# Rescheduling of the four-tile DLRM tower: gram/embedding interleave, tile-ahead transposes, pair moves, and the PSUM and embedding-buffer guards

A Trainium2 kernel in raw Bass, reviewed for correctness before it was run.

## The reference

~~~python
import numpy as np
import jax
import jax.numpy as jnp
def _softmax(x, axis=-1):
    return jax.nn.softmax(x, axis=axis)
def _gelu(x):
    return jax.nn.gelu(x, approximate=True)
def _silu(x):
    return jax.nn.silu(x)
def _sigmoid(x):
    return jax.nn.sigmoid(x)
def _layernorm(x, axis=-1, eps=1e-05):
    m = jnp.mean(x, axis=axis, keepdims=True)
    v = jnp.var(x, axis=axis, keepdims=True)
    return (x - m) / jnp.sqrt(v + eps)
def _scatter_add(tgt, idx, src, axis=0):
    return tgt.at[idx].add(src)
def _segment_sum(src, seg, n):
    return jax.ops.segment_sum(src, seg, n)
kernel_name = 'mk_dlrm_tower_d1_rec_r8_9e8956'
def setup_inputs(seed: int=0):
    np.random.seed(seed)
    _w = jnp.asarray
    def _rec_inputs():
        import jax
        import jax.numpy as jnp
        _tk = jax.random.key(seed)
        dense_ctx = jax.random.normal(jax.random.fold_in(_tk, 190), (512, 16), jnp.float32)
        ids = jnp.stack([jax.random.randint(jax.random.fold_in(_tk, 200 + f), (512,), 0, v, jnp.int32) for f, v in enumerate([1000, 1000, 125000, 1250, 1000, 12500, 1250, 1250, 1000, 12500, 1000, 1250, 1250, 1250, 1000, 1000, 1000, 1000, 12500, 12500, 1000, 1250, 1250, 1250, 12500, 12500, 1000])], axis=1)
        tbl_0 = 0.05 * jax.random.normal(jax.random.fold_in(_tk, 500 + 0), (1000, 128), jnp.float32)
        tbl_1 = 0.05 * jax.random.normal(jax.random.fold_in(_tk, 500 + 1), (1000, 128), jnp.float32)
        tbl_2 = 0.05 * jax.random.normal(jax.random.fold_in(_tk, 500 + 2), (125000, 128), jnp.float32)
        tbl_3 = 0.05 * jax.random.normal(jax.random.fold_in(_tk, 500 + 3), (1250, 128), jnp.float32)
        tbl_4 = 0.05 * jax.random.normal(jax.random.fold_in(_tk, 500 + 4), (1000, 128), jnp.float32)
        tbl_5 = 0.05 * jax.random.normal(jax.random.fold_in(_tk, 500 + 5), (12500, 128), jnp.float32)
        tbl_6 = 0.05 * jax.random.normal(jax.random.fold_in(_tk, 500 + 6), (1250, 128), jnp.float32)
        tbl_7 = 0.05 * jax.random.normal(jax.random.fold_in(_tk, 500 + 7), (1250, 128), jnp.float32)
        tbl_8 = 0.05 * jax.random.normal(jax.random.fold_in(_tk, 500 + 8), (1000, 128), jnp.float32)
        tbl_9 = 0.05 * jax.random.normal(jax.random.fold_in(_tk, 500 + 9), (12500, 128), jnp.float32)
        tbl_10 = 0.05 * jax.random.normal(jax.random.fold_in(_tk, 500 + 10), (1000, 128), jnp.float32)
        tbl_11 = 0.05 * jax.random.normal(jax.random.fold_in(_tk, 500 + 11), (1250, 128), jnp.float32)
        tbl_12 = 0.05 * jax.random.normal(jax.random.fold_in(_tk, 500 + 12), (1250, 128), jnp.float32)
        tbl_13 = 0.05 * jax.random.normal(jax.random.fold_in(_tk, 500 + 13), (1250, 128), jnp.float32)
        tbl_14 = 0.05 * jax.random.normal(jax.random.fold_in(_tk, 500 + 14), (1000, 128), jnp.float32)
        tbl_15 = 0.05 * jax.random.normal(jax.random.fold_in(_tk, 500 + 15), (1000, 128), jnp.float32)
        tbl_16 = 0.05 * jax.random.normal(jax.random.fold_in(_tk, 500 + 16), (1000, 128), jnp.float32)
        tbl_17 = 0.05 * jax.random.normal(jax.random.fold_in(_tk, 500 + 17), (1000, 128), jnp.float32)
        tbl_18 = 0.05 * jax.random.normal(jax.random.fold_in(_tk, 500 + 18), (12500, 128), jnp.float32)
        tbl_19 = 0.05 * jax.random.normal(jax.random.fold_in(_tk, 500 + 19), (12500, 128), jnp.float32)
        tbl_20 = 0.05 * jax.random.normal(jax.random.fold_in(_tk, 500 + 20), (1000, 128), jnp.float32)
        tbl_21 = 0.05 * jax.random.normal(jax.random.fold_in(_tk, 500 + 21), (1250, 128), jnp.float32)
        tbl_22 = 0.05 * jax.random.normal(jax.random.fold_in(_tk, 500 + 22), (1250, 128), jnp.float32)
        tbl_23 = 0.05 * jax.random.normal(jax.random.fold_in(_tk, 500 + 23), (1250, 128), jnp.float32)
        tbl_24 = 0.05 * jax.random.normal(jax.random.fold_in(_tk, 500 + 24), (12500, 128), jnp.float32)
        tbl_25 = 0.05 * jax.random.normal(jax.random.fold_in(_tk, 500 + 25), (12500, 128), jnp.float32)
        tbl_26 = 0.05 * jax.random.normal(jax.random.fold_in(_tk, 500 + 26), (1000, 128), jnp.float32)
        _rk = jax.random.fold_in(_tk, 7)
        W_top1 = 0.0161733 * jax.random.normal(jax.random.fold_in(_tk, 801), (3823, 512), jnp.float32)
        W_top2 = 0.0441942 * jax.random.normal(jax.random.fold_in(_tk, 802), (512, 256), jnp.float32)
        W_top3 = 0.0625 * jax.random.normal(jax.random.fold_in(_tk, 803), (256, 1), jnp.float32)
        b_top1 = jnp.zeros((512,), jnp.float32)
        b_top2 = jnp.zeros((256,), jnp.float32)
        return (dense_ctx, ids, tbl_0, tbl_1, tbl_2, tbl_3, tbl_4, tbl_5, tbl_6, tbl_7, tbl_8, tbl_9, tbl_10, tbl_11, tbl_12, tbl_13, tbl_14, tbl_15, tbl_16, tbl_17, tbl_18, tbl_19, tbl_20, tbl_21, tbl_22, tbl_23, tbl_24, tbl_25, tbl_26, W_top1, b_top1, W_top2, b_top2, W_top3)
    dense_ctx, ids, tbl_0, tbl_1, tbl_2, tbl_3, tbl_4, tbl_5, tbl_6, tbl_7, tbl_8, tbl_9, tbl_10, tbl_11, tbl_12, tbl_13, tbl_14, tbl_15, tbl_16, tbl_17, tbl_18, tbl_19, tbl_20, tbl_21, tbl_22, tbl_23, tbl_24, tbl_25, tbl_26, W_top1, b_top1, W_top2, b_top2, W_top3 = _rec_inputs()
    def _L0_rec_setup():
        import jax, jax.numpy as jnp
        import numpy as np
        NUM_FEATURES = 27
        FEATURE_DIM = 128
        BATCH = 2048
        _TRIU_I, _TRIU_J = np.triu_indices(NUM_FEATURES, k=1)
        key = jax.random.key(seed)
        embeddings = jax.random.normal(key, (BATCH, NUM_FEATURES, FEATURE_DIM), dtype=jnp.float32)
        return {'embeddings': embeddings}
    _L0_rec_all = _L0_rec_setup()
    _L0_rec_in = {k: v for k, v in _L0_rec_all.items() if k in ()}
    del _L0_rec_all
    return {'dense_ctx': dense_ctx, 'ids': ids, 'tbl_0': tbl_0, 'tbl_1': tbl_1, 'tbl_2': tbl_2, 'tbl_3': tbl_3, 'tbl_4': tbl_4, 'tbl_5': tbl_5, 'tbl_6': tbl_6, 'tbl_7': tbl_7, 'tbl_8': tbl_8, 'tbl_9': tbl_9, 'tbl_10': tbl_10, 'tbl_11': tbl_11, 'tbl_12': tbl_12, 'tbl_13': tbl_13, 'tbl_14': tbl_14, 'tbl_15': tbl_15, 'tbl_16': tbl_16, 'tbl_17': tbl_17, 'tbl_18': tbl_18, 'tbl_19': tbl_19, 'tbl_20': tbl_20, 'tbl_21': tbl_21, 'tbl_22': tbl_22, 'tbl_23': tbl_23, 'tbl_24': tbl_24, 'tbl_25': tbl_25, 'tbl_26': tbl_26, 'W_top1': W_top1, 'b_top1': b_top1, 'W_top2': W_top2, 'b_top2': b_top2, 'W_top3': W_top3}
def reference(dense_ctx, ids, tbl_0, tbl_1, tbl_2, tbl_3, tbl_4, tbl_5, tbl_6, tbl_7, tbl_8, tbl_9, tbl_10, tbl_11, tbl_12, tbl_13, tbl_14, tbl_15, tbl_16, tbl_17, tbl_18, tbl_19, tbl_20, tbl_21, tbl_22, tbl_23, tbl_24, tbl_25, tbl_26, W_top1, b_top1, W_top2, b_top2, W_top3):
    import jax
    import jax.numpy as jnp
    def _L0_rec_ref(embeddings):
        import jax, jax.numpy as jnp
        import numpy as np
        NUM_FEATURES = 27
        FEATURE_DIM = 128
        BATCH = 2048
        _TRIU_I, _TRIU_J = np.triu_indices(NUM_FEATURES, k=1)
        B = embeddings.shape[0]
        interactions = jnp.einsum('bfd,bgd->bfg', embeddings, embeddings)
        flat_interactions = interactions[:, _TRIU_I, _TRIU_J]
        flat_embeddings = embeddings.reshape(B, -1)
        return jnp.concatenate([flat_embeddings, flat_interactions], axis=1)
    e = jnp.stack([tbl_0[ids[:, 0]], tbl_1[ids[:, 1]], tbl_2[ids[:, 2]], tbl_3[ids[:, 3]], tbl_4[ids[:, 4]], tbl_5[ids[:, 5]], tbl_6[ids[:, 6]], tbl_7[ids[:, 7]], tbl_8[ids[:, 8]], tbl_9[ids[:, 9]], tbl_10[ids[:, 10]], tbl_11[ids[:, 11]], tbl_12[ids[:, 12]], tbl_13[ids[:, 13]], tbl_14[ids[:, 14]], tbl_15[ids[:, 15]], tbl_16[ids[:, 16]], tbl_17[ids[:, 17]], tbl_18[ids[:, 18]], tbl_19[ids[:, 19]], tbl_20[ids[:, 20]], tbl_21[ids[:, 21]], tbl_22[ids[:, 22]], tbl_23[ids[:, 23]], tbl_24[ids[:, 24]], tbl_25[ids[:, 25]], tbl_26[ids[:, 26]]], axis=1)
    z = _L0_rec_ref(e)
    z = z.reshape(z.shape[0], -1)
    h = jnp.concatenate([z, dense_ctx], axis=1)
    h = jnp.maximum(h @ W_top1 + b_top1, 0.0)
    h = jnp.maximum(h @ W_top2 + b_top2, 0.0)
    y = h @ W_top3
    return y
_drawn_inputs = setup_inputs
def setup_inputs(seed=0):
    import zlib
    import numpy as np
    out = dict(_drawn_inputs(seed))
    spreads = {'b_top1': (0.0, 0.1), 'b_top2': (0.0, 0.1)}
    factors = {}
    for name, (base, spread) in spreads.items():
        noise = np.random.default_rng([zlib.crc32(name.encode()), seed]).standard_normal(out[name].shape)
        drawn = base * np.exp(spread * noise) if base else spread * noise
        out[name] = jnp.asarray(drawn.astype(out[name].dtype))
    for name, factor in factors.items():
        out[name] = (out[name] * factor).astype(out[name].dtype)
    return out
~~~

## The kernel before

This version passed the check below.

~~~python
import concourse.bass as bass
from concourse import mybir
from contextlib import ExitStack
def dlrm_tower(nc, dense_ctx, ids, tables, W_top1, b_top1, W_top2, b_top2, W_top3, y_out):
    f32, f32r, i32 = mybir.dt.float32, mybir.dt.float32r, mybir.dt.int32
    ALU = mybir.AluOpType
    ACT = mybir.ActivationFunctionType
    P = 128
    B, F = ids.shape
    D = tables[0].shape[1]
    CTX = dense_ctx.shape[1]
    H1, H2 = W_top2.shape
    NT = B // P
    QF = 4
    NQ = -(-F // QF)
    RING = 14
    SPG = 4
    ROWS = P // SPG
    NG = P // SPG
    GP = 8
    PG = NG // GP
    FM = F + F % 2
    GM = SPG * FM
    GSTEP = 256
    CI = -(-(F + 1) // 4)
    CTX_AT = 3 * ROWS
    PER_DMA = 2
    STAGE_A, STAGE_Y = 10, 6
    STAGE = STAGE_A + STAGE_Y
    PAIR0 = F * D
    CTX0 = PAIR0 + F * (F - 1) // 2
    HC = H1 // P
    MC = H2 // P
    assert B == NT * P and D == P and CTX < ROWS and H1 == 512 and H2 == 256 and F == 4 * CI - 1 and F <= ROWS
    assert STAGE_Y * H1 <= NG * GM
    def pair_row(f):
        return PAIR0 + f * (F - 1) - f * (f - 1) // 2
    def place(f):
        return divmod(f, CI)
    def quad_features(q):
        return range(QF * q, min(QF * q + QF, F))
    ctx = ExitStack()
    with ctx:
        sizes = [("w_hi", F * H1), ("w_lo", F * H1), ("e", 2 * P * ROWS), ("wp", 2 * CI * H1), ("x", 2 * CI * P),
                 ("y", NG * GM), ("stage_a", STAGE_A * H1), ("w2", HC * H2), ("rows", RING * D), ("ident", P),
                 ("ids_sb", NT * F), ("ctx_sb", NT * CTX), ("b2", 8), ("w3", 8)]
        home, end = {}, -(-nc.sbuf_base // 32) * 32
        for name, n in sizes:
            home[name] = end
            end += -(-4 * n // 32) * 32
        def sb(name, shape, dt, at=None):
            return nc.alloc_sbuf_tensor_at(name, shape, dt, offset=home[name] if at is None else at)
        def sem(name):
            return ctx.enter_context(nc.semaphore(name))
        w_hi = sb("w_hi", [P, F, H1], f32r)
        w_lo = sb("w_lo", [P, F, H1], f32r)
        e = sb("e", [P, 2, P, ROWS], f32r)
        wp = sb("wp", [P, 2, CI, H1], f32r)
        w_pairs = sb("w_pairs", [P, CI, H1], f32, at=home["wp"] + 4 * CI * H1)
        x = sb("x", [P, 2, CI, P], f32r)
        x_hi, x_lo = x[:, 0, :, :], x[:, 1, :, :]
        y = sb("y", [P, NG * GM], f32)
        y_groups = y[:, :].rearrange("p (g m) -> p g m", m=GM)
        h1 = y[:, 0:H1]
        stage_y = y[:, 0:STAGE_Y * H1].rearrange("p (s n) -> p s n", n=H1)
        stage_a = sb("stage_a", [P, STAGE_A * H1], f32)
        x_full = stage_a[:, 0:CI * P].rearrange("p (c b) -> p c b", c=CI)
        h1T = stage_a[:, 2 * H1:3 * H1].rearrange("p (c b) -> p c b", c=HC)
        h2T = stage_a[:, 3 * H1:3 * H1 + MC * P].rearrange("p (m b) -> p m b", m=MC)
        y_row = stage_a[0:1, 4 * H1:4 * H1 + P]
        stage_s = stage_a[:, :].rearrange("p (s n) -> p s n", n=H1)
        w2 = sb("w2", [P, HC, H2], f32)
        rows = sb("rows", [P, RING, D], f32)
        ident = sb("ident", [P, P], f32)
        ids_sb = sb("ids_sb", [P, NT, F], i32)
        ctx_sb = sb("ctx_sb", [P, NT, CTX], f32)
        b2 = sb("b2", [P, MC], f32)
        w3 = sb("w3", [P, MC], f32)
        h1_ps = [ctx.enter_context(nc.psum_tensor(f"h1_ps{i}", [P, H1], f32)) for i in range(2)]
        tp_ps = [ctx.enter_context(nc.psum_tensor(f"tp_ps{i}", [P, QF, P], f32)) for i in range(2)]
        gram_ps = ctx.enter_context(nc.psum_tensor("gram_ps", [P, 4 * 512], f32))
        h1T_ps = [gram_ps[:, 512 * i:512 * i + HC // 2 * P] for i in range(2)]
        h2T_ps = [gram_ps[:, 512 * m:512 * m + P] for m in range(MC)]
        y_ps = gram_ps[0:1, 512 * MC:512 * MC + P]
        ids0_loaded = sem("ids0_loaded")
        ids_loaded = sem("ids_loaded")
        ctx_loaded = sem("ctx_loaded")
        ident_zeroed = sem("ident_zeroed")
        ident_ready = sem("ident_ready")
        pads_ready = sem("pads_ready")
        rows_landed = [sem(f"rows_landed{i}") for i in range(RING)]
        w_landed = [sem(f"w_landed{i}") for i in range(STAGE // PER_DMA)]
        pairs_zeroed = sem("pairs_zeroed")
        pairs_loaded = sem("pairs_loaded")
        w_hi_ready = sem("w_hi_ready")
        w_lo_ready = sem("w_lo_ready")
        small_loaded = sem("small_loaded")
        transposed = sem("transposed")
        e_hi_ready = sem("e_hi_ready")
        e_lo_ready = sem("e_lo_ready")
        gram_done = sem("gram_done")
        e_used = sem("e_used")
        half_a_ready = sem("half_a_ready")
        y_sum_ready = sem("y_sum_ready")
        x_zeroed = sem("x_zeroed")
        x_act_moved = sem("x_act_moved")
        x_dve_moved = sem("x_dve_moved")
        x_hi_ready = sem("x_hi_ready")
        x_lo_ready = sem("x_lo_ready")
        wp_hi_ready = sem("wp_hi_ready")
        wp_lo_ready = sem("wp_lo_ready")
        h1_done = sem("h1_done")
        h1_ready = sem("h1_ready")
        h1_transposed = sem("h1_transposed")
        h1T_dve_ready = sem("h1T_dve_ready")
        h1T_act_ready = sem("h1T_act_ready")
        h2_done = sem("h2_done")
        h2_act_ready = sem("h2_act_ready")
        h2_dve_ready = sem("h2_dve_ready")
        y_done = sem("y_done")
        y_ready = sem("y_ready")
        y_stored = sem("y_stored")
        def features(part, f0, f1):
            return e[:, part, :, f0:f1].rearrange("p b f -> p f b")
        def stage(c, n=1):
            s = c % STAGE
            return stage_s[:, s:s + n, :] if s < STAGE_A else stage_y[:, s - STAGE_A:s - STAGE_A + n, :]
        def w_sem(c):
            return w_landed[c % STAGE // PER_DMA]
        def w_count(c):
            return 16 * (c // STAGE + 1)
        def gram_view(part, b):
            banks = gram_ps[:, part % 2 * PG * GSTEP:(part % 2 + 1) * PG * GSTEP]
            return banks.rearrange("p (g m) -> p g m", m=GSTEP)[:, :, b * GM:(b + 1) * GM]
        def moves(half, s):
            gs = slice(half * NG // 2, (half + 1) * NG // 2)
            for q in range(4):
                n = min(CI, F - CI * q)
                to = x_full[ROWS * q:ROWS * q + F, 0:n, :].rearrange("p c (g s) -> p c g s", s=SPG)
                at = s * FM + CI * q
                yield to[:, :, gs, s], y_groups[ROWS * s:ROWS * s + F, gs, at:at + n].rearrange("p g c -> p c g")
        def pair_weight_loads():
            for f in range(F - 1):
                q, c = place(f)
                yield w_pairs[ROWS * q + f + 1:ROWS * q + F, c, :], W_top1[pair_row(f):pair_row(f) + F - 1 - f, :]
            for q in range(4):
                f = 0
                while f < min(CI * (q + 1), F) - 1:
                    g0, g1 = max(CI * q, f + 1), min(CI * (q + 1), F)
                    c = place(g0)[1]
                    at = pair_row(f) + g0 - f - 1
                    if f + 1 < g0 and f + 2 < CI * q + 1:
                        step = pair_row(f + 1) - pair_row(f) - 1
                        src = W_top1[at:at + 2 * step, :].rearrange("(a c) n -> a c n", a=2)[:, 0:g1 - g0, :]
                        yield w_pairs[ROWS * q + f:ROWS * q + f + 2, c:c + g1 - g0, :], src
                        f += 2
                    else:
                        src = W_top1[at:at + g1 - g0, :].rearrange("(a c) n -> a c n", a=1)
                        yield w_pairs[ROWS * q + f:ROWS * q + f + 1, c:c + g1 - g0, :], src
                        f += 1
            yield w_pairs[CTX_AT:CTX_AT + CTX, CI - 1, :], W_top1[CTX0:CTX0 + CTX, :]
            yield w_pairs[CTX_AT + CTX:CTX_AT + CTX + 1, CI - 1, :], b_top1.rearrange("(a n) -> a n", a=1)
        X_RUNS = [(P, 0, 3), (P, 3, CI - 1), (CTX_AT, CI - 1, CI)]
        NR = len(X_RUNS)
        def run_of(part, run):
            partitions, c0, c1 = run
            return part[0:partitions, c0:c1, :]
        N_PAIR_LOADS = len(list(pair_weight_loads()))
        block = ctx.enter_context(nc.Block())
        @block.sync
        def _(sp):
            ids_v = ids.rearrange("(t p) f -> p t f", p=P)
            sp.dma_start(ids_sb[:, 0, :], ids_v[:, 0, :]).then_inc(ids0_loaded, 16)
            for c in range(0, F, PER_DMA):
                n = min(PER_DMA, F - c)
                if c >= STAGE:
                    sp.wait_ge(w_lo_ready, c + n - STAGE)
                if c >= 6:
                    sp.wait_ge(rows_landed[(c - 6) % RING], 16 * ((c - 6) // RING + 1))
                sp.dma_start(stage(c, n),
                             W_top1[c * D:(c + n) * D, :].rearrange("(c p) n -> p c n", p=P)).then_inc(w_sem(c), 16)
                if c == 0:
                    sp.dma_start(ids_sb[:, 1:NT, :], ids_v[:, 1:NT, :]).then_inc(ids_loaded, 16)
                    sp.dma_start(ctx_sb[:, :, :], dense_ctx.rearrange("(t p) f -> p t f", p=P)).then_inc(ctx_loaded, 16)
            sp.wait_ge(pairs_zeroed, 1)
            for dst, src in pair_weight_loads():
                sp.dma_start(dst, src).then_inc(pairs_loaded, 16)
            sp.dma_start(w2[:, :, :], W_top2.rearrange("(c p) n -> p c n", p=P)).then_inc(small_loaded, 16)
            sp.dma_start(b2[:, :], b_top2.rearrange("(m p) -> p m", p=P),
                         allow_slow_non_contiguous=True).then_inc(small_loaded, 16)
            sp.dma_start(w3[:, :], W_top3.rearrange("(m p) o -> p (m o)", p=P),
                         allow_slow_non_contiguous=True).then_inc(small_loaded, 16)
            for t in range(NT):
                sp.wait_ge(y_ready, t + 1)
                sp.dma_start(y_out[t * P:(t + 1) * P, :].rearrange("p o -> o p"), y_row).then_inc(y_stored, 16)
            sp.wait_ge(y_stored, 16 * NT)
        @block.gpsimd
        def _(pool):
            nc.gpsimd.memset(ident[:, :], 0.0).then_inc(ident_zeroed, 1)
            pool.wait_ge(ident_zeroed, 1)
            nc.gpsimd.affine_select(out=ident[:, :], in_=ident[:, :], compare_op=ALU.not_equal, fill=1.0,
                                    base=0, pattern=[[-1, P]], channel_multiplier=1).then_inc(ident_ready, 1)
            for k in range(NT * NQ):
                t, q = divmod(k, NQ)
                if k == 0:
                    pool.wait_ge(ids0_loaded, 16)
                if k == NQ:
                    pool.wait_ge(ids_loaded, 16)
                for f in quad_features(q):
                    n = t * F + f
                    if n >= RING:
                        old_t, old_f = divmod(n - RING, F)
                        pool.wait_ge(transposed, old_t * NQ + old_f // QF + 1)
                    nc.gpsimd.indirect_dma_start(
                        rows[:, n % RING, :], None, tables[f],
                        bass.IndirectOffsetOnAxis(ids_sb[:, t, f:f + 1], 0)).then_inc(rows_landed[n % RING], 16)
        @block.scalar
        def _(act):
            def split_w(c):
                act.wait_ge(w_sem(c), w_count(c))
                nc.scalar.activation(w_hi[:, c, :], stage(c)[:, 0, :], ACT.Copy).then_inc(w_hi_ready, 1)
            def split_e(t, q):
                k = t * NQ + q
                fs = quad_features(q)
                if q == 0 and t >= 1:
                    act.wait_ge(e_used, NQ * t)
                    act.wait_ge(gram_done, GP * t)
                act.wait_ge(transposed, k + 1)
                last = nc.scalar.activation(features(0, fs[0], fs[-1] + 1), tp_ps[k % 2][:, 0:len(fs), :], ACT.Copy)
                if q == NQ - 1:
                    if t == 0:
                        act.wait_ge(pads_ready, 3)
                    else:
                        act.wait_ge(h1_done, t)
                    last = nc.scalar.activation(x_hi[CTX_AT:CTX_AT + CTX, CI - 1, :],
                                                tp_ps[k % 2][0:CTX, QF - 1, :], ACT.Copy)
                last.then_inc(e_hi_ready, 1)
            def half_a(t, part):
                act.wait_ge(gram_done, GP * t + part + 1)
                if part == 0 and t == 0:
                    act.wait_ge(w_lo_ready, F)
                if part == 0 and t >= 1:
                    act.wait_ge(h1_transposed, 2 * t)
                nc.scalar.activation(y_groups[:, part * PG:(part + 1) * PG, :], gram_view(part, 0), ACT.Copy,
                                     scale=0.5).then_inc(half_a_ready, 1)
            def move_x(t, half, s):
                act.wait_ge(y_sum_ready, GP * t + GP // 2 * (half + 1))
                if t == 0:
                    act.wait_ge(x_zeroed, 1)
                if t >= 1:
                    act.wait_ge(x_lo_ready, NR * t)
                for dst, src in moves(half, s):
                    last = nc.scalar.activation(dst, src, ACT.Copy)
                if half == 1 and s == 1:
                    last.then_inc(x_act_moved, 1)
            def split_x(t):
                act.wait_ge(x_act_moved, t + 1)
                act.wait_ge(x_dve_moved, t + 1)
                if t >= 1:
                    act.wait_ge(h1_done, t)
                for run in X_RUNS:
                    nc.scalar.activation(run_of(x_hi, run), run_of(x_full, run), ACT.Copy).then_inc(x_hi_ready, 1)
            def split_wp():
                act.wait_ge(pairs_loaded, 16 * N_PAIR_LOADS)
                for c in range(CI):
                    nc.scalar.activation(wp[:, 0, c, :], w_pairs[:, c, :], ACT.Copy).then_inc(wp_hi_ready, 1)
            def relu_h1(t):
                act.wait_ge(h1_done, t + 1)
                for half in range(2):
                    cols = slice(half * H1 // 2, (half + 1) * H1 // 2)
                    nc.scalar.activation(h1[:, cols], h1_ps[t % 2][:, cols], ACT.Relu).then_inc(h1_ready, 1)
            def copy_h1T(t):
                act.wait_ge(h1_transposed, 2 * t + 2)
                nc.scalar.activation(h1T[:, HC // 2:HC, :].rearrange("p c b -> p (c b)"), h1T_ps[1],
                                     ACT.Copy).then_inc(h1T_act_ready, 1)
            def relu_h2(t):
                act.wait_ge(h2_done, MC * t + 1)
                nc.scalar.activation(h2T[:, 0, :], h2T_ps[0], ACT.Relu, bias=b2[:, 0:1]).then_inc(h2_act_ready, 1)
            def sums(t, first, end):
                for part in range(first, end):
                    half_a(t, part)
            for q in range(NQ):
                for c in quad_features(q):
                    split_w(c)
                split_e(0, q)
            for t in range(1, NT):
                u = t - 1
                sums(u, 0, GP)
                split_e(t, 0)
                if u >= 1:
                    relu_h2(u - 1)
                split_e(t, 1)
                move_x(u, 0, 0)
                move_x(u, 0, 1)
                split_e(t, 2)
                move_x(u, 1, 0)
                move_x(u, 1, 1)
                split_x(u)
                split_e(t, 3)
                if t == 1:
                    split_wp()
                split_e(t, 4)
                relu_h1(u)
                split_e(t, 5)
                copy_h1T(u)
                if t == NT - 1:
                    relu_h2(u)
                split_e(t, 6)
            u = NT - 1
            sums(u, 0, 5)
            move_x(u, 0, 0)
            sums(u, 5, 6)
            move_x(u, 0, 1)
            sums(u, 6, 8)
            move_x(u, 1, 0)
            move_x(u, 1, 1)
            split_x(u)
            relu_h1(u)
            copy_h1T(u)
            relu_h2(u)
        @block.vector
        def _(dve):
            def split_w(c):
                dve.wait_ge(w_hi_ready, c + 1)
                nc.vector.tensor_tensor(w_lo[:, c, :], stage(c)[:, 0, :], w_hi[:, c, :],
                                        ALU.subtract).then_inc(w_lo_ready, 1)
            def split_e(t, q):
                k = t * NQ + q
                fs = quad_features(q)
                dve.wait_ge(e_hi_ready, k + 1)
                last = nc.vector.tensor_tensor(features(1, fs[0], fs[-1] + 1), tp_ps[k % 2][:, 0:len(fs), :],
                                               features(0, fs[0], fs[-1] + 1), ALU.subtract)
                if q == NQ - 1:
                    last = nc.vector.tensor_tensor(x_lo[CTX_AT:CTX_AT + CTX, CI - 1, :],
                                                   tp_ps[k % 2][0:CTX, QF - 1, :],
                                                   x_hi[CTX_AT:CTX_AT + CTX, CI - 1, :], ALU.subtract)
                last.then_inc(e_lo_ready, 1)
            def add_b(t, part):
                dve.wait_ge(half_a_ready, GP * t + part + 1)
                sums = y_groups[:, part * PG:(part + 1) * PG, :]
                nc.vector.tensor_tensor(sums, sums, gram_view(part, 1), ALU.add).then_inc(y_sum_ready, 1)
            def move_x(t, half, s):
                dve.wait_ge(y_sum_ready, GP * t + GP // 2 * (half + 1))
                dve.wait_ge(x_zeroed, 1)
                if t >= 1:
                    dve.wait_ge(x_lo_ready, NR * t)
                for dst, src in moves(half, s):
                    last = nc.vector.tensor_copy(dst, src)
                if half == 1 and s == 3:
                    last.then_inc(x_dve_moved, 1)
            def split_x(t):
                for i, run in enumerate(X_RUNS):
                    dve.wait_ge(x_hi_ready, NR * t + i + 1)
                    nc.vector.tensor_tensor(run_of(x_lo, run), run_of(x_full, run), run_of(x_hi, run),
                                            ALU.subtract).then_inc(x_lo_ready, 1)
            def split_wp():
                for c in range(CI):
                    dve.wait_ge(wp_hi_ready, c + 1)
                    nc.vector.tensor_tensor(wp[:, 1, c, :], w_pairs[:, c, :], wp[:, 0, c, :],
                                            ALU.subtract).then_inc(wp_lo_ready, 1)
            def copy_h1T(t):
                dve.wait_ge(h1_transposed, 2 * t + 1)
                nc.vector.tensor_copy(h1T[:, 0:HC // 2, :].rearrange("p c b -> p (c b)"),
                                      h1T_ps[0]).then_inc(h1T_dve_ready, 1)
            def relu_h2(t):
                dve.wait_ge(h2_done, MC * t + 2)
                nc.vector.tensor_scalar(h2T[:, 1, :], h2T_ps[1], b2[:, 1:2], 0.0, ALU.add,
                                        ALU.max).then_inc(h2_dve_ready, 1)
            def copy_y(t):
                dve.wait_ge(y_done, t + 1)
                if t >= 1:
                    dve.wait_ge(y_stored, 16 * t)
                nc.vector.tensor_copy(y_row, y_ps).then_inc(y_ready, 1)
            def sums(t, first, end):
                for part in range(first, end):
                    add_b(t, part)
            nc.vector.memset(w_pairs[:, :, :], 0.0).then_inc(pairs_zeroed, 1)
            nc.vector.memset(x_hi[CTX_AT:P, CI - 1, :].bitcast(f32), 1.0).then_inc(pads_ready, 1)
            nc.vector.memset(x_lo[CTX_AT:P, CI - 1, :].bitcast(f32), 0.0).then_inc(pads_ready, 1)
            nc.vector.memset(e[:, :, :, F:ROWS].bitcast(f32), 0.0).then_inc(pads_ready, 1)
            for q in range(NQ):
                for c in quad_features(q):
                    split_w(c)
                split_e(0, q)
            dve.wait_ge(w_lo_ready, F)
            nc.vector.memset(x_full, 0.0).then_inc(x_zeroed, 1)
            for t in range(1, NT):
                u = t - 1
                sums(u, 0, GP)
                split_e(t, 0)
                if u >= 1:
                    relu_h2(u - 1)
                split_e(t, 1)
                if u >= 1:
                    copy_y(u - 1)
                move_x(u, 0, 2)
                move_x(u, 0, 3)
                split_e(t, 2)
                move_x(u, 1, 2)
                move_x(u, 1, 3)
                split_x(u)
                split_e(t, 3)
                if t == 1:
                    split_wp()
                split_e(t, 4)
                split_e(t, 5)
                copy_h1T(u)
                if t == NT - 1:
                    relu_h2(u)
                    copy_y(u)
                split_e(t, 6)
            u = NT - 1
            sums(u, 0, 5)
            move_x(u, 0, 2)
            sums(u, 5, 6)
            move_x(u, 0, 3)
            sums(u, 6, 8)
            move_x(u, 1, 2)
            move_x(u, 1, 3)
            split_x(u)
            copy_h1T(u)
            relu_h2(u)
            copy_y(u)
        @block.tensor
        def _(pe):
            def transposes(t, q):
                k = t * NQ + q
                if k == 0:
                    pe.wait_ge(ident_ready, 1)
                if k >= 2:
                    pe.wait_ge(e_lo_ready, k - 1)
                for i, f in enumerate(quad_features(q)):
                    n = t * F + f
                    pe.wait_ge(rows_landed[n % RING], 16 * (n // RING + 1))
                    last = nc.tensor.transpose(tp_ps[k % 2][:, i, :], rows[:, n % RING, :], ident[:, :])
                if q == NQ - 1:
                    if t == 0:
                        pe.wait_ge(ctx_loaded, 16)
                    last = nc.tensor.transpose(tp_ps[k % 2][0:CTX, QF - 1, :], ctx_sb[:, t, :], ident[:, :])
                last.then_inc(transposed, 1)
            def embeddings_h1(t, q, first=0, end=QF):
                if q == 0 and first == 0 and t >= 2:
                    pe.wait_ge(h1_ready, 2 * (t - 1))
                pe.wait_ge(e_lo_ready, t * NQ + q + 1)
                for f in quad_features(q)[first:end]:
                    if t == 0:
                        pe.wait_ge(w_lo_ready, f + 1)
                    out, hi, lo = h1_ps[t % 2][:, :], features(0, f, f + 1)[:, 0, :], features(1, f, f + 1)[:, 0, :]
                    nc.tensor.matmul(out, hi, w_hi[:, f, :], start=f == 0, stop=False)
                    nc.tensor.matmul(out, hi, w_lo[:, f, :], start=False, stop=False)
                    last = nc.tensor.matmul(out, lo, w_hi[:, f, :], start=False, stop=False)
                    if f == quad_features(q)[-1]:
                        last.then_inc(e_used, 1)
            def gram(t, part):
                if part == 0:
                    pe.wait_ge(e_lo_ready, (t + 1) * NQ)
                    if t == 0:
                        pe.wait_ge(pads_ready, 3)
                    if t >= 1:
                        pe.wait_ge(h1T_dve_ready, t)
                        pe.wait_ge(h1T_act_ready, t)
                    if t == NT - 1:
                        pe.wait_ge(y_ready, t)
                    elif t >= 2:
                        pe.wait_ge(y_ready, t - 1)
                if part >= 2:
                    pe.wait_ge(y_sum_ready, GP * t + part - 1)
                for g in range(PG):
                    b = SPG * (part * PG + g)
                    at = (part % 2 * PG + g) * GSTEP
                    pair = e[:, :, b:b + SPG, :]
                    last = nc.tensor.matmul(gram_ps[:, at:at + 2 * GM],
                                            pair[:, 0, :, :].rearrange("p s f -> p (s f)"),
                                            pair[:, :, :, 0:FM], start=True, stop=True)
                last.then_inc(gram_done, 1)
            def pairs_h1(t, first=0, end=CI):
                for c in range(first, end):
                    for i, (_, start, _) in enumerate(X_RUNS):
                        if c == start:
                            pe.wait_ge(x_lo_ready, NR * t + i + 1)
                    if t == 0:
                        pe.wait_ge(wp_lo_ready, c + 1)
                    out = h1_ps[t % 2][:, :]
                    nc.tensor.matmul(out, x_hi[:, c, :], wp[:, 0, c, :], start=False, stop=False)
                    nc.tensor.matmul(out, x_hi[:, c, :], wp[:, 1, c, :], start=False, stop=False)
                    last = nc.tensor.matmul(out, x_lo[:, c, :], wp[:, 0, c, :], start=False, stop=c == CI - 1)
                if end == CI:
                    last.then_inc(h1_done, 1)
            def transpose_h1(t):
                for half in range(2):
                    pe.wait_ge(h1_ready, 2 * t + half + 1)
                    for i in range(HC // 2):
                        c = half * HC // 2 + i
                        last = nc.tensor.transpose(h1T_ps[half][:, i * P:(i + 1) * P], h1[:, c * P:(c + 1) * P],
                                                   ident[:, :])
                    last.then_inc(h1_transposed, 1)
            def layer2(t):
                if t == 0:
                    pe.wait_ge(small_loaded, 48)
                for m in range(MC):
                    for c in range(HC):
                        if m == 0 and c == 0:
                            pe.wait_ge(h1T_dve_ready, t + 1)
                        if m == 0 and c == HC // 2:
                            pe.wait_ge(h1T_act_ready, t + 1)
                        if t + 2 < NT and c == 0:
                            pe.wait_ge(y_sum_ready, GP * (t + 2) - 1)
                        last = nc.tensor.matmul(h2T_ps[m], w2[:, c, m * P:(m + 1) * P], h1T[:, c, :],
                                                start=c == 0, stop=c == HC - 1)
                    last.then_inc(h2_done, 1)
            def layer3(t):
                if t + 2 < NT:
                    pe.wait_ge(y_sum_ready, GP * (t + 2))
                pe.wait_ge(h2_act_ready, t + 1)
                nc.tensor.matmul(y_ps, w3[:, 0:1], h2T[:, 0, :], start=True, stop=False)
                pe.wait_ge(h2_dve_ready, t + 1)
                nc.tensor.matmul(y_ps, w3[:, 1:2], h2T[:, 1, :], start=False, stop=True).then_inc(y_done, 1)
            def grams(t):
                gram(t, 0)
                gram(t, 1)
                embeddings_h1(t, 6, 0, 1)
                gram(t, 2)
                embeddings_h1(t, 6, 1, 2)
                gram(t, 3)
                embeddings_h1(t, 6, 2)
                gram(t, 4)
                if t + 1 < NT:
                    transposes(t + 1, 0)
                gram(t, 5)
                gram(t, 6)
                gram(t, 7)
            transposes(0, 0)
            for q in range(1, NQ):
                transposes(0, q)
                embeddings_h1(0, q - 1)
            for t in range(1, NT):
                u = t - 1
                grams(u)
                if u >= 1:
                    layer2(u - 1)
                transposes(t, 1)
                embeddings_h1(t, 0)
                if u >= 1:
                    layer3(u - 1)
                transposes(t, 2)
                embeddings_h1(t, 1)
                transposes(t, 3)
                embeddings_h1(t, 2)
                if t >= 2:
                    pairs_h1(u, 0, 3)
                transposes(t, 4)
                embeddings_h1(t, 3)
                if t == 1:
                    pairs_h1(u, 0, 3)
                else:
                    pairs_h1(u, 3)
                transposes(t, 5)
                if t == 1:
                    pairs_h1(u, 3)
                embeddings_h1(t, 4)
                transpose_h1(u)
                if t == NT - 1:
                    layer2(u)
                transposes(t, 6)
                embeddings_h1(t, 5)
                if t == NT - 1:
                    layer3(u)
            u = NT - 1
            grams(u)
            pairs_h1(u)
            transpose_h1(u)
            layer2(u)
            layer3(u)
_TABLES = [f"tbl_{f}" for f in range(27)]
_INS = ["dense_ctx", "ids"] + _TABLES + ["W_top1", "b_top1", "W_top2", "b_top2", "W_top3"]
def kernel(**inputs):
    import numpy as _np
    import concourse.bacc as _bacc
    from concourse import mybir as _mybir
    from concourse.bass_utils import run_bass_kernel_spmd as _run
    nc = _bacc.Bacc("TRN2", target_bir_lowering=False, num_devices=1, dynamic_dma_scratch_size=2048)
    arrays, aps = {}, {}
    for name in _INS:
        a = _np.ascontiguousarray(inputs[name])
        arrays[f"in_{name}"] = a
        aps[name] = nc.dram_tensor(f"in_{name}", a.shape, _mybir.dt.from_np(a.dtype), kind="ExternalInput").ap()
    y = nc.dram_tensor("out_y", (aps["ids"].shape[0], 1), _mybir.dt.from_np(_np.dtype("float32")),
                       kind="ExternalOutput").ap()
    dlrm_tower(nc, aps["dense_ctx"], aps["ids"], [aps[n] for n in _TABLES], aps["W_top1"], aps["b_top1"],
               aps["W_top2"], aps["b_top2"], aps["W_top3"], y)
    return _run(nc, [arrays], core_ids=[0]).results[0]["out_y"]
~~~

## The change

The change shortens the critical path of the software pipeline over the four batch tiles. Tensor-engine work on embedding quads 5 and 6 is spread between the gram parts, so the engine stays busy while the sums drain. Transposes run one quad further ahead, and the first half of the pair moves starts inside the sums. The waits become finer to allow this: `e_used` is checked per quad, and the gram's reuse of PSUM is split into a wait for layer 2's readers (banks 0 and 1) and a wait for `y_ready` (bank 2).

~~~diff
--- before.py
+++ after.py
@@ -221,10 +221,11 @@
                 nc.scalar.activation(w_hi[:, c, :], stage(c)[:, 0, :], ACT.Copy).then_inc(w_hi_ready, 1)
             def split_e(t, q):
                 k = t * NQ + q
                 fs = quad_features(q)
-                if q == 0 and t >= 1:
-                    act.wait_ge(e_used, NQ * t)
+                if t >= 1:
+                    act.wait_ge(e_used, NQ * (t - 1) + q + 1)
+                if t >= 1 and q == 0:
                     act.wait_ge(gram_done, GP * t)
                 act.wait_ge(transposed, k + 1)
                 last = nc.scalar.activation(features(0, fs[0], fs[-1] + 1), tp_ps[k % 2][:, 0:len(fs), :], ACT.Copy)
                 if q == NQ - 1:
@@ -284,29 +285,34 @@
                     split_w(c)
                 split_e(0, q)
             for t in range(1, NT):
                 u = t - 1
-                sums(u, 0, GP)
+                sums(u, 0, 5)
+                move_x(u, 0, 0)
+                sums(u, 5, 6)
+                move_x(u, 0, 1)
+                sums(u, 6, GP)
                 split_e(t, 0)
                 if u >= 1:
                     relu_h2(u - 1)
                 split_e(t, 1)
-                move_x(u, 0, 0)
-                move_x(u, 0, 1)
+                move_x(u, 1, 0)
                 split_e(t, 2)
-                move_x(u, 1, 0)
                 move_x(u, 1, 1)
                 split_x(u)
                 split_e(t, 3)
                 if t == 1:
                     split_wp()
                 split_e(t, 4)
+                split_e(t, 5)
                 relu_h1(u)
-                split_e(t, 5)
-                copy_h1T(u)
-                if t == NT - 1:
+                if t < NT - 1:
+                    split_e(t, 6)
+                    copy_h1T(u)
+                else:
+                    copy_h1T(u)
                     relu_h2(u)
-                split_e(t, 6)
+                    split_e(t, 6)
             u = NT - 1
             sums(u, 0, 5)
             move_x(u, 0, 0)
             sums(u, 5, 6)
@@ -385,31 +391,36 @@
             dve.wait_ge(w_lo_ready, F)
             nc.vector.memset(x_full, 0.0).then_inc(x_zeroed, 1)
             for t in range(1, NT):
                 u = t - 1
-                sums(u, 0, GP)
+                sums(u, 0, 5)
+                move_x(u, 0, 2)
+                sums(u, 5, 6)
+                move_x(u, 0, 3)
+                sums(u, 6, GP)
                 split_e(t, 0)
                 if u >= 1:
                     relu_h2(u - 1)
                 split_e(t, 1)
                 if u >= 1:
                     copy_y(u - 1)
-                move_x(u, 0, 2)
-                move_x(u, 0, 3)
+                move_x(u, 1, 2)
                 split_e(t, 2)
-                move_x(u, 1, 2)
                 move_x(u, 1, 3)
                 split_x(u)
                 split_e(t, 3)
                 if t == 1:
                     split_wp()
                 split_e(t, 4)
                 split_e(t, 5)
-                copy_h1T(u)
-                if t == NT - 1:
+                if t < NT - 1:
+                    split_e(t, 6)
+                    copy_h1T(u)
+                else:
+                    copy_h1T(u)
                     relu_h2(u)
+                    split_e(t, 6)
                     copy_y(u)
-                split_e(t, 6)
             u = NT - 1
             sums(u, 0, 5)
             move_x(u, 0, 2)
             sums(u, 5, 6)
@@ -458,12 +469,14 @@
                         pe.wait_ge(pads_ready, 3)
                     if t >= 1:
                         pe.wait_ge(h1T_dve_ready, t)
                         pe.wait_ge(h1T_act_ready, t)
-                    if t == NT - 1:
-                        pe.wait_ge(y_ready, t)
-                    elif t >= 2:
-                        pe.wait_ge(y_ready, t - 1)
+                small = t if t == NT - 1 else t - 1
+                if part == 0 and small >= 1:
+                    pe.wait_ge(h2_act_ready, small)
+                    pe.wait_ge(h2_dve_ready, small)
+                if part == 1 and small >= 1:
+                    pe.wait_ge(y_ready, small)
                 if part >= 2:
                     pe.wait_ge(y_sum_ready, GP * t + part - 1)
                 for g in range(PG):
                     b = SPG * (part * PG + g)
@@ -517,54 +530,64 @@
                 nc.tensor.matmul(y_ps, w3[:, 1:2], h2T[:, 1, :], start=False, stop=True).then_inc(y_done, 1)
             def grams(t):
                 gram(t, 0)
                 gram(t, 1)
-                embeddings_h1(t, 6, 0, 1)
+                embeddings_h1(t, 5, 0, 1)
                 gram(t, 2)
-                embeddings_h1(t, 6, 1, 2)
+                embeddings_h1(t, 5, 1, 2)
                 gram(t, 3)
-                embeddings_h1(t, 6, 2)
+                embeddings_h1(t, 5, 2, 3)
                 gram(t, 4)
+                embeddings_h1(t, 5, 3, 4)
                 if t + 1 < NT:
                     transposes(t + 1, 0)
                 gram(t, 5)
+                embeddings_h1(t, 6, 0, 1)
                 gram(t, 6)
+                embeddings_h1(t, 6, 1, 2)
                 gram(t, 7)
+                embeddings_h1(t, 6, 2)
             transposes(0, 0)
-            for q in range(1, NQ):
+            transposes(0, 1)
+            for q in range(2, NQ):
                 transposes(0, q)
-                embeddings_h1(0, q - 1)
+                embeddings_h1(0, q - 2)
+            embeddings_h1(0, 4)
             for t in range(1, NT):
                 u = t - 1
                 grams(u)
+                transposes(t, 1)
                 if u >= 1:
                     layer2(u - 1)
-                transposes(t, 1)
+                transposes(t, 2)
                 embeddings_h1(t, 0)
                 if u >= 1:
                     layer3(u - 1)
-                transposes(t, 2)
+                transposes(t, 3)
                 embeddings_h1(t, 1)
-                transposes(t, 3)
+                transposes(t, 4)
                 embeddings_h1(t, 2)
                 if t >= 2:
                     pairs_h1(u, 0, 3)
-                transposes(t, 4)
+                transposes(t, 5)
+                if t >= 2:
+                    pairs_h1(u, 3)
                 embeddings_h1(t, 3)
                 if t == 1:
-                    pairs_h1(u, 0, 3)
+                    pairs_h1(u)
+                if t < NT - 1:
+                    transposes(t, 6)
+                    if t == 1:
+                        embeddings_h1(t, 4)
+                    transpose_h1(u)
+                    if t > 1:
+                        embeddings_h1(t, 4)
                 else:
-                    pairs_h1(u, 3)
-                transposes(t, 5)
-                if t == 1:
-                    pairs_h1(u, 3)
-                embeddings_h1(t, 4)
-                transpose_h1(u)
-                if t == NT - 1:
+                    transpose_h1(u)
+                    embeddings_h1(t, 4, 0, 2)
                     layer2(u)
-                transposes(t, 6)
-                embeddings_h1(t, 5)
-                if t == NT - 1:
+                    transposes(t, 6)
+                    embeddings_h1(t, 4, 2)
                     layer3(u)
             u = NT - 1
             grams(u)
             pairs_h1(u)
~~~

## The check

The check is the build for the chip, then a run in the instruction-level simulator with its race detector on. The run must end, and the outputs must be finite and agree with the reference within bounds. The ways it can end:

A. it passes
B. a data race: two accesses to the same memory (SBUF, PSUM or DRAM) that nothing orders, a PSUM bank conflict among them
C. a semaphore race: a wait that different increments can meet, or an increment or clear that is not ordered with a wait and can change what the wait sees
D. deadlock or hang: instructions wait on each other for ever, whether the build finds the cycle, the simulator stops, or the run times out
E. NaN or inf turns up in an output or on the way
F. wrong values: finite, but they differ from the reference by more than the check allows
G. a read of memory that was never written or still holds another tile's data, or an access out of bounds
H. the build refuses the kernel: no space, an operand or instruction that the hardware rules do not allow, or a check of the builder such as low-precision accumulation
I. the chip stops the program with an error

## The review, before the run

Constants: NT=4, NQ=7, F=27, so quads 0–5 hold four features and quad 6 holds three. GP=8, CI=7, NR=3.

**Layer-1 coverage per tile (least trusted).** `h1_ps[t % 2]` must receive each quad exactly once, because only `start=f == 0` resets it and every other matmul adds.
- Tiles 1 and 2: quads 0–4 in the loop, 5 and 6 in `grams`. Each occurs once.
- Tile 3: quad 4 is split as `embeddings_h1(t, 4, 0, 2)` and `embeddings_h1(t, 4, 2)`. It occurs once.
- In `grams`, quad 5 is split 0/1/2/3 and quad 6 is split 0/1/2. Both are complete.
- Tile 0: `for q in range(2, NQ)` gives q = 2..6, so `embeddings_h1(0, q - 2)` already runs quads 0, 1, 2, 3 and 4. The line after the loop, `embeddings_h1(0, 4)`, runs quad 4 again.

The second pass issues the same three matmuls for each of features 16–19 with `start=False`. The Trainium skill's PSUM page says a matmul without the first flag adds where the written bit is set, and it is set here. Tile 0's pre-activation therefore contains `e[16:20] @ W` twice.

Size of the error: the repeated term has standard deviation about sqrt(512)·0.05·0.0162 ≈ 0.018. The whole pre-activation is about 0.13, from context 0.065, bias 0.1 and embeddings 0.048. Carried through both ReLU layers, this is roughly 0.009 on outputs near 0.1, in rows 0–127. The hi/lo float32r split aims at far smaller errors.

**`e_used` counts.** The duplicate also adds an increment: tile 0 produces 8, not 7. `act.wait_ge(e_used, NQ * (t - 1) + q + 1)` is then met one quad early. It causes no race, because `act.wait_ge(transposed, k + 1)` also guards the write. For q ≥ 1, `transposes(t, q)` follows all of `grams(t-1)` in tensor-engine order. For q = 0, quad 0 was read long before and `gram_done` ≥ 8t is awaited. An extra increment cannot block a `wait_ge`.

**Gram PSUM.** Even parts and `h1T_ps`/`h2T_ps` use banks 0–1; odd parts use banks 2–3; `y_ps` is in bank 2. Part 0 waits for `h1T_*_ready` and, for tiles 2 and 3, `h2_act_ready`/`h2_dve_ready` ≥ 1 and 3. Part 1 waits for `y_ready` ≥ 1 and 3. These match the layer 2/3 calls issued by then. Where t + 2 < NT, `layer2` still waits for `y_sum_ready` ≥ 8(t+2)−1 and `layer3` for 8(t+2). `transpose_h1(u)` follows `layer3(u-1)`, which waited for both layer-2 readers.

**tp_ps.** `pe.wait_ge(e_lo_ready, k - 1)` still protects both buffers with the longer lookahead.

**Pair moves.** Half 0 reads groups 0–15 after `y_sum_ready` ≥ 8u+4, while later sums touch groups 16–31. `x_full` is protected by `x_lo_ready` ≥ 3u. `x_act_moved` and `x_dve_moved` still sit on each engine's last move.

**h1 in `y`.** `relu_h1` follows `h1_done`, hence all moves. The next `half_a` waits for `h1_transposed`.

**Deadlock.**
- Tile 1: `pairs_h1(0)` needs `split_wp`, which both engines reach after `split_e(1,3)`. That needs only `transposes(1,3)`, already issued. `relu_h1(0)` after `split_e(1,5)` needs `transposes(1,5)`, issued before `pairs_h1`.
- Tile 2: `transposes(2,6)` precedes `transpose_h1(1)`, and both engines do `split_e(2,6)` before `copy_h1T(1)`. This is consistent.
- Tile 3: `transpose_h1(2)` needs only `split_e(3,5)` and `h1_done` ≥ 3. `layer2(2)` and `transposes(3,6)` then follow in the order in which ACT and DVE consume them.
- Gather ring: row n waits for row n−14's quad, always an earlier one.

**Uninitialised reads, shapes, space.** No allocation or access pattern changed. The pads and `x_zeroed` are still awaited.

Every changed ordering closes. The arithmetic of tile 0 does not.

A 2%, B 3%, C 1%, D 1%, E 0.5%, F 91%, G 0.5%, H 0.5%, I 0.5%

Forecast: F.

## The result

The version gave wrong values.

~~~text
output 0 (512, 1): relative error 6.484e-02 (under 2e-2 is asked for); farthest at (121, 0): 0.14035466313362122 for 0.11535077542066574
~~~

## The repair

A later version passed the same check. Against the failing version:

~~~diff
--- before.py
+++ after.py
@@ -551,7 +551,6 @@
             for q in range(2, NQ):
                 transposes(0, q)
                 embeddings_h1(0, q - 2)
-            embeddings_h1(0, 4)
             for t in range(1, NT):
                 u = t - 1
                 grams(u)
~~~

## Why

**Fault.** Tile 0 adds the layer-1 contribution of embedding quad 4 twice. The lines are in the tensor engine's opening section:

`for q in range(2, NQ):`
`embeddings_h1(0, q - 2)`
`embeddings_h1(0, 4)`

With F = 27 and QF = 4, NQ is 7, so q takes the values 2, 3, 4, 5, 6. The loop therefore runs quads 0, 1, 2, 3 and 4. The line after the loop runs quad 4 again. `grams(0)` then runs quads 5 and 6, each once in pieces.

Before the change the loop was `range(1, NQ)` with `q - 1`. It covered quads 0 to 5 and left quad 6 to `grams`. With a lag of two and quads 5 and 6 in `grams`, the new loop needs no tail.

**How it becomes a wrong value.** Only feature 0 resets the accumulator, through `start=f == 0`. Features 16 to 19 issue their three matmuls with `start=False`, so the second pass adds the same products into `h1_ps[0]` again. Its operands are still intact: tile 1's embeddings overwrite quad 4 of `e` only after `transposes(1, 4)`, which comes later in the tensor engine's order.

The first-layer sum of rows 0 to 127 therefore holds the terms of features 16 to 19 twice. The biased sum passes through both ReLU layers to `y`. Nothing is unordered or non-finite, so the run ends with finite output. Tile 2 uses the same bank but begins again with `start=True`, so the surplus does not carry over.

**The message.** The farthest output is (121, 0), a row of tile 0. It differs by about 0.025, and the overall relative error is 6.484e-02 against 2e-2. A repeated term of standard deviation near 0.018 in a pre-activation near 0.13 fits that scale.

**Side effect.** The second pass also increments `e_used`, giving tile 0 eight increments instead of seven. `act.wait_ge(e_used, NQ * (t - 1) + q + 1)` can then pass one quad early. `act.wait_ge(transposed, k + 1)`, together with `gram_done` for quad 0, still orders the overwrites, so this does not produce the wrong values.

**Repair.** It deletes one line, `embeddings_h1(0, 4)`, and the version passes. This is a cure: each quad of tile 0 is accumulated once, and `e_used` returns to seven per tile. The rest of the change stays in the passing version, so the moved sums, the split PSUM waits, the longer transpose lookahead and the reordered tails are not the cause.

**Not settled.** The message gives one row only. It does not show that rows outside tile 0 agreed, nor how the relative error is normalised.

## On a chip

The fault would do harm on a chip: rows 0 to 127 would come out wrong with no error raised. This rests on the code's `start=False` flags and on the Trainium skill's PSUM page, which says that a matmul without the first flag adds wherever the written bit is already set.

## The review in hindsight

The review was right in both cause and letter. The deciding step was to list which quads each tile receives: "`for q in range(2, NQ)` gives q = 2..6, so `embeddings_h1(0, q - 2)` already runs quads 0, 1, 2, 3 and 4", followed by the observation that the next line runs quad 4 again.

It then placed the damage in rows 0–127, where the reported farthest row 121 lies. Its estimate of "roughly 0.009 on outputs near 0.1" is a typical size, and the worst element's 0.025 is compatible with that.

It also separated the extra `e_used` increment from the numerical fault and argued from tensor-engine order, and from the `gram_done` wait for quad 0, that it frees no buffer too soon. The run reported wrong values and no race, in line with that.

## What to carry to other kernels

When a software pipeline's lag changes, write out for each tile the exact set of work items issued by the prologue, the loop and the epilogue, and check that every item occurs once. A repeated accumulating matmul with `start=False` can be ordered and finite, as it was here; the run then shows it through the comparison with the reference, not as a race or a NaN. A surplus call that increments a semaphore also adds a surplus increment, so recount every cumulative `wait_ge` on that semaphore and see what else orders the buffer.
